# A change to a kernel

A Trainium2 kernel in raw Bass. Each change is traced through the code before it is run; then its result is given, and at the end why.

## The inputs

The reference program's inputs, by name, type and shape:

~~~text
dense_ctx: float32 [1024, 16]
ids: int32 [1024, 32]
tbl_0: float32 [12500, 16]
tbl_1: float32 [1250, 16]
tbl_2: float32 [12500, 16]
tbl_3: float32 [125000, 16]
tbl_4: float32 [12500, 16]
tbl_5: float32 [1250, 16]
tbl_6: float32 [1250, 16]
tbl_7: float32 [1000, 16]
tbl_8: float32 [1000, 16]
tbl_9: float32 [1250, 16]
tbl_10: float32 [12500, 16]
tbl_11: float32 [12500, 16]
tbl_12: float32 [125000, 16]
tbl_13: float32 [125000, 16]
tbl_14: float32 [1250, 16]
tbl_15: float32 [12500, 16]
tbl_16: float32 [12500, 16]
tbl_17: float32 [125000, 16]
tbl_18: float32 [1250, 16]
tbl_19: float32 [1000, 16]
tbl_20: float32 [1000, 16]
tbl_21: float32 [125000, 16]
tbl_22: float32 [125000, 16]
tbl_23: float32 [125000, 16]
tbl_24: float32 [125000, 16]
tbl_25: float32 [1000, 16]
tbl_26: float32 [12500, 16]
tbl_27: float32 [125000, 16]
tbl_28: float32 [12500, 16]
tbl_29: float32 [1250, 16]
tbl_30: float32 [125000, 16]
tbl_31: float32 [1000, 16]
W_top1: float32 [208, 512]
b_top1: float32 [512]
W_top2: float32 [512, 256]
b_top2: float32 [256]
W_top3: float32 [256, 1]
L0_rec_W0: float32 [32, 32, 64]
L0_rec_W1: float32 [32, 64, 64]
L0_rec_W2: float32 [32, 64, 64]
~~~

## The kernel

This version passes the check below.

~~~python
from contextlib import ExitStack
import concourse.bass as bass
from concourse import mybir
F32 = mybir.dt.float32
I32 = mybir.dt.int32
ALU = mybir.AluOpType
ACT = mybir.ActivationFunctionType
AX_X = mybir.AxisListType.X
P = 128
BATCH = 1024
FIELDS = 32
DIM = 16
MAPS = 64
DENSE = 16
HID1, HID2 = 512, 256
ROWS = [12500, 1250, 12500, 125000, 12500, 1250, 1250, 1000, 1000, 1250, 12500, 12500, 125000, 125000, 1250,
        12500, 12500, 125000, 1250, 1000, 1000, 125000, 125000, 125000, 125000, 1000, 12500, 125000, 12500,
        1250, 125000, 1000]
COLS = BATCH * DIM
HALF = 512
PAIR = 2 * HALF
ROWS_OF = [32, 32] + [64] * 15
STEPS = len(ROWS_OF)
FIRST_ROW = [sum(ROWS_OF[:s]) for s in range(STEPS + 1)]
QUART = P // FIELDS
GATHERS_OF = [n // QUART for n in ROWS_OF]
GATHERS = max(GATHERS_OF)
TILES = FIELDS * MAPS // P
SHIFT = [13, 14, 15, 16] + list(range(1, 13))
LOW = 4
GROUP = 2
X0_ROWS = FIELDS + max(SHIFT)
SLOTS = 24
RING = 4
POOL_RING = 4
POOL_OF = {0: (0, 0), STEPS - 2: (5, 4), STEPS - 1: (5, 4)}
POOL_COUNT = [POOL_OF.get(s, (3, 3)) for s in range(STEPS)]
POOL_BEFORE = {0: [], 3: [2, 3, 5], 4: [2, 3, 4, 5], 5: [2, 3, 4, 5, 5]}
GATHERS_AFTER = {1: [1, 1, 8], 2: [1, 1, 4]}
def columns(s):
    return slice(DIM * FIRST_ROW[s], DIM * FIRST_ROW[s + 1])
def width(s):
    return DIM * ROWS_OF[s]
def half(s):
    return width(s) // 2
def pool_tiles(s, l):
    return list(range(TILES - POOL_COUNT[s][l - 1], TILES)) if l else []
def groups_of(s, l):
    tiles = list(range(TILES - POOL_COUNT[s][l - 1])) if l else list(range(LOW))
    return [tiles[i:i + GROUP] for i in range(0, len(tiles), GROUP)]
STAGES = [(0, 0)] + [x for s in range(STEPS) for x in ((s, 1), (s + 1, 0), (s, 2)) if x[0] < STEPS]
NUMBER = {x: n for n, x in enumerate(STAGES)}
def before(x):
    return sum(len(groups_of(*y)) for y in STAGES[:NUMBER[x]])
def after(x):
    return before(x) + len(groups_of(*x))
def pool_before(x):
    return sum(len(pool_tiles(*y)) for y in STAGES[:NUMBER[x]])
def pool_after(x):
    return pool_before(x) + len(pool_tiles(*x))
LAST = STEPS - 1
CHUNKS = [(0, 5), (5, 9), (9, 13), (13, 16), (16, 17)]
FINAL = len(CHUNKS) - 1
TURN = {end: c for c, (_, end) in enumerate(CHUNKS[:FINAL])}
CHUNK_ROWS = [FIRST_ROW[end] - FIRST_ROW[a] for a, end in CHUNKS]
CHUNK_B = max(CHUNK_ROWS)
def runs(c):
    a, end = CHUNKS[c]
    cuts = [a] + [s for s in range(a + 1, end) if ROWS_OF[s] != ROWS_OF[s - 1]] + [end]
    return list(zip(cuts, cuts[1:]))
def inputs_after(c):
    return sum(2 * 3 * len(runs(i)) for i in range(c + 1)) - (2 if c == FINAL else 0)
H1_TILES, H2_TILES = HID1 // P, HID2 // P
BANKS_OF_CHUNK = 4
PIECES_OF_CHUNK = H1_TILES + H2_TILES + 1
def summed2_after(s):
    return FIRST_ROW[min(s + 1, LAST)] // 2 + (1 if s == LAST else 0)
def slot(s, j):
    return (TILES * s + j) % SLOTS
def cin_tower_kernel(nc, table, ids, id_offset, dense_t, w0_a, w0_b, w0_sq, w1, w2,
                     wt1_a, wt1_b, bt1, wt2, bt2, wt3, x0_rows, out):
    with ExitStack() as ctx:
        def sb(name, shape, dt=F32):
            return ctx.enter_context(nc.sbuf_tensor(name, shape, dt))
        def psum(name, shape):
            return ctx.enter_context(nc.psum_tensor(name, shape, F32))
        def sem(name):
            return ctx.enter_context(nc.semaphore(name))
        ids_sb = sb("ids_sb", [P, BATCH // QUART], I32)
        off_sb = sb("off_sb", [P, 1], I32)
        row_sb = sb("row_sb", [P, BATCH // QUART], I32)
        emb = sb("emb", [P, 2, GATHERS * DIM])
        w0s_sb = sb("w0s_sb", [P, LOW, MAPS])
        wsq_sb = sb("wsq_sb", [P, MAPS])
        w1_sb = sb("w1_sb", [P, TILES, MAPS])
        w2_sb = sb("w2_sb", [P, TILES, MAPS])
        x0g = sb("x0g", [P, PAIR])
        x0bc = sb("x0bc", [P, SLOTS, PAIR])
        prod = sb("prod", [P, RING, GROUP, PAIR])
        squares = sb("squares", [P, PAIR])
        pool_prod = sb("pool_prod", [P, POOL_RING, PAIR])
        x1_sb = sb("x1_sb", [P, PAIR])
        x2_sb = sb("x2_sb", [P, PAIR])
        relu = sb("relu", [P, 3, HALF])
        z = sb("z", [P, 3, BATCH // 2])
        zt_a = sb("zt_a", [P, CHUNK_B])
        zt_b = sb("zt_b", [MAPS + DENSE, BATCH])
        wt1a_sb = sb("wt1a_sb", [P, HID1])
        wt1b_sb = sb("wt1b_sb", [MAPS + DENSE, HID1])
        wt2_sb = sb("wt2_sb", [P, H1_TILES, HID2])
        h1 = sb("h1", [P, H1_TILES, CHUNK_B])
        h2 = sb("h2", [P, H2_TILES, CHUNK_B])
        y_sb = sb("y_sb", [1, CHUNK_B])
        wt3_sb = sb("wt3_sb", [P, HID2 // P])
        bt1_sb = sb("bt1_sb", [P, HID1 // P])
        bt2_sb = sb("bt2_sb", [P, HID2 // P])
        w0a_in = pool_prod[:, 0, 0:LOW * MAPS].rearrange("p (t k) -> p t k", k=MAPS)
        w0b_in = pool_prod[:, 1, 0:LOW * MAPS].rearrange("p (t k) -> p t k", k=MAPS)
        wsq_in = pool_prod[:, 2, 0:MAPS]
        y_ps = [psum(f"y{i}_ps", [P, HALF]) for i in range(2)]
        x1_ps = psum("x1_ps", [P, 2, HALF])
        x2_ps = psum("x2_ps", [P, 2, HALF])
        x0g_ps = psum("x0g_ps", [P, 2, HALF])
        final_ps = [x0g_ps[:, 0, :], x0g_ps[:, 1, :], x1_ps[:, 0, :], x1_ps[:, 1, :]]
        ids_in = sem("ids_in")
        weights_in = sem("weights_in")
        mlp_in = sem("mlp_in")
        rows_done = sem("rows_done")
        gathered = [sem(f"gathered{i}") for i in range(2)]
        scratch_out = [sem(f"scratch_out{i}") for i in range(2)]
        x0g_in = sem("x0g_in")
        bc_in = [sem(f"bc_in{g}") for g in range(TILES // GROUP)]
        w0_ready = sem("w0_ready")
        x0g_placed = sem("x0g_placed")
        squared = sem("squared")
        squares_used = sem("squares_used")
        products = sem("products")
        products_used = sem("products_used")
        pool_products = sem("pool_products")
        pool_products_used = sem("pool_products_used")
        spread_done = [sem(f"spread{l}_done") for l in range(2)]
        copied = [sem(f"copied{l}") for l in range(2)]
        relu_done = [sem(f"relu{l}_done") for l in range(3)]
        summed = [sem(f"summed{l}") for l in range(3)]
        zt_ready = sem("zt_ready")
        zt_last = sem("zt_last")
        mlp_mm = sem("mlp_mm")
        mlp_act = sem("mlp_act")
        stored = sem("stored")
        def y_bank(x):
            return y_ps[NUMBER[x] % 2]
        block = ctx.enter_context(nc.Block())
        @block.sync
        def _(sp):
            def store_rows(s):
                turn, cols = s % 2, columns(s)
                sp.wait_ge(gathered[turn], 16 * sum(GATHERS_OF[turn:s + 1:2]))
                for a, b in ((0, FIELDS), (FIELDS, X0_ROWS)):
                    sp.dma_start(x0_rows[a:b, cols].rearrange("f (q c) -> f q c", q=QUART),
                                 emb[0:QUART * (b - a), turn, 0:DIM * GATHERS_OF[s]]).then_inc(scratch_out[turn], 16)
            def load_x0g(s):
                if s > 0:
                    sp.wait_ge(x0g_placed, s)
                    sp.wait_ge(squared, s)
                rows = bass.AP(x0_rows.tensor, DIM * FIRST_ROW[s],
                               [[COLS, FIELDS], [QUART * COLS, QUART], [1, width(s)]])
                sp.dma_start(x0g[:, 0:width(s)], rows).then_inc(x0g_in, 16)
            def wait_free(k):
                s, j = divmod(k, TILES)
                if j in pool_tiles(s, 2):
                    sp.wait_ge(pool_products, pool_before((s, 2)) + pool_tiles(s, 2).index(j) + 1)
                else:
                    sp.wait_ge(products, before((s, 2)) + j // GROUP + 1)
            def load_tiles(s):
                for j in range(TILES):
                    k = TILES * s + j
                    if k >= SLOTS:
                        wait_free(k - SLOTS)
                    rows = x0_rows[SHIFT[j]:SHIFT[j] + FIELDS, columns(s)].unsqueeze(1).to_broadcast(
                        [FIELDS, QUART, width(s)])
                    sp.dma_start(x0bc[:, slot(s, j), 0:width(s)], rows).then_inc(bc_in[j // GROUP], 16)
            sp.dma_start(ids_sb[:], ids).then_inc(ids_in, 16)
            sp.dma_start(off_sb[:], id_offset).then_inc(ids_in, 16)
            for dst, src in ((w0a_in, w0_a), (w0b_in, w0_b), (wsq_in, w0_sq), (w1_sb[:], w1), (w2_sb[:], w2)):
                sp.dma_start(dst, src).then_inc(weights_in, 16)
            for s in range(STEPS):
                store_rows(s)
                sp.wait_ge(scratch_out[s % 2], 32 * (s // 2 + 1))
                load_x0g(s)
                load_tiles(s)
                if s == 1:
                    for dst, src in ((wt1a_sb[:], wt1_a), (wt1b_sb[:], wt1_b), (wt2_sb[:], wt2), (wt3_sb[:], wt3),
                                     (bt1_sb[:], bt1), (bt2_sb[:], bt2), (zt_b[MAPS:, :], dense_t)):
                        sp.dma_start(dst, src).then_inc(mlp_in, 16)
            sp.wait_ge(stored, 16 * len(CHUNKS))
        @block.gpsimd
        def _(pool):
            def gather(s, a, b):
                turn = s % 2
                if a == 0 and s >= 2:
                    pool.wait_ge(scratch_out[turn], 32 * (s // 2))
                for n in range(a, b):
                    at = FIRST_ROW[s] // QUART + n
                    pool.indirect_dma_start(emb[:, turn, DIM * n:DIM * (n + 1)], None, table,
                                            bass.IndirectOffsetOnAxis(row_sb[:, at:at + 1], 0)
                                            ).then_inc(gathered[turn], 16)
            def layer(s, l, x):
                if not pool_tiles(s, l):
                    return
                gathers = GATHERS_AFTER[l]
                done = 0 if l == 1 else sum(GATHERS_AFTER[1])
                pool.wait_ge(copied[l - 1], 4 * (s + 1))
                for k, j in enumerate(pool_tiles(s, l)):
                    pool.wait_ge(bc_in[j // GROUP], 32 * (s + 1))
                    n = pool_before((s, l)) + k
                    if n >= POOL_RING:
                        pool.wait_ge(pool_products_used, n - POOL_RING + 1)
                    pool.tensor_tensor(pool_prod[:, n % POOL_RING, 0:width(s)], x0bc[:, slot(s, j), 0:width(s)],
                                       x[:, 0:width(s)], ALU.mult).then_inc(pool_products, 1)
                    if s + 2 < STEPS:
                        gather(s + 2, done, done + gathers[k])
                        done += gathers[k]
            pool.wait_ge(ids_in, 32)
            for cols in (slice(0, GATHERS_OF[0]), slice(GATHERS_OF[0], BATCH // QUART)):
                pool.tensor_tensor(row_sb[:, cols], ids_sb[:, cols],
                                   off_sb[:].to_broadcast([P, cols.stop - cols.start]), ALU.add).then_inc(rows_done, 1)
            pool.wait_ge(rows_done, 1)
            gather(0, 0, GATHERS_OF[0])
            pool.wait_ge(rows_done, 2)
            gather(1, 0, GATHERS_OF[1])
            gather(2, 0, GATHERS_OF[2])
            pool.wait_ge(w0_ready, 2)
            for s in range(STEPS):
                layer(s, 1, x1_sb)
                layer(s, 2, x2_sb)
        @block.vector
        def _(dve):
            def product(s, n, group, x, h=None):
                if n >= RING and h != 1:
                    dve.wait_ge(products_used, n - RING + 1)
                at, count = slot(s, group[0]), len(group)
                halves = slice(0, 2) if h is None else slice(h, h + 1)
                out, left = (t.rearrange("p t (h c) -> p t h c", h=2)[:, :, halves, :]
                             for t in (prod[:, n % RING, 0:count, 0:width(s)], x0bc[:, at:at + count, 0:width(s)]))
                right = x[:, halves, 0:half(s)].unsqueeze(1).to_broadcast(list(left.shape))
                made = dve.tensor_tensor(out, left, right, ALU.mult)
                if h != 0:
                    made.then_inc(products, 1)
            def layer0(s):
                dve.wait_ge(x0g_placed, s + 1)
                for g, group in enumerate(groups_of(s, 0)):
                    dve.wait_ge(bc_in[g], 32 * (s + 1))
                    product(s, before((s, 0)) + g, group, x0g_ps)
            def layer(s, l, x):
                for g, group in enumerate(groups_of(s, l)):
                    if l == 1:
                        dve.wait_ge(bc_in[g], 32 * (s + 1))
                    n = before((s, l)) + g
                    if g == 0:
                        for h in range(2):
                            dve.wait_ge(spread_done[l - 1], 4 * s + 2 * h + 2)
                            product(s, n, group, x, h)
                    else:
                        product(s, n, group, x)
            def sums(s, l):
                if l == 2:
                    dve.wait_ge(relu_done[2], summed2_after(LAST))
                else:
                    dve.wait_ge(relu_done[l], s + 1)
                dve.tensor_reduce(z[:, l, FIRST_ROW[s] // 2:FIRST_ROW[s + 1] // 2],
                                  relu[:, l, 0:half(s)].rearrange("p (b d) -> p b d", d=DIM), AX_X,
                                  ALU.add).then_inc(summed[l], 1)
            def last_input():
                dve.wait_ge(summed[2], 1)
                for h in range(2):
                    rows = ROWS_OF[LAST] // 2
                    at = FIRST_ROW[LAST] + rows * h
                    dve.tensor_copy(zt_b[0:MAPS, at:at + rows],
                                    z[MAPS * h:MAPS * (h + 1), 2, FIRST_ROW[LAST] // 2:]).then_inc(zt_last, 1)
            dve.wait_ge(weights_in, 16 * 5)
            dve.tensor_tensor(w0s_sb[:], w0a_in, w0b_in, ALU.add).then_inc(w0_ready, 1)
            dve.tensor_scalar(wsq_sb[:], wsq_in, 1.0 / QUART, None, ALU.mult).then_inc(w0_ready, 1)
            layer0(0)
            for s in range(STEPS):
                layer(s, 1, x1_ps)
                if s < LAST:
                    layer0(s + 1)
                sums(s, 0)
                layer(s, 2, x2_ps)
                sums(s, 1)
            sums(LAST, 2)
            last_input()
        @block.scalar
        def _(act):
            def place_x0g(s):
                act.wait_ge(x0g_in, 16 * (s + 1))
                if s > 0:
                    act.wait_ge(products, after((s - 1, 0)))
                act.activation(x0g_ps[:, :, 0:half(s)], x0g[:, 0:width(s)].rearrange("p (h c) -> p h c", h=2),
                               ACT.Copy).then_inc(x0g_placed, 1)
            def square(s):
                if s > 0:
                    act.wait_ge(squares_used, s)
                act.activation(squares[:, 0:width(s)], x0g[:, 0:width(s)], ACT.Square).then_inc(squared, 1)
            def finish(s, l, x=None, x_sb=None):
                ps = y_bank((s, l))
                act.wait_ge(products_used, after((s, l)))
                if x is not None:
                    for h in range(2):
                        for copy in range(2):
                            act.activation(x[MAPS * copy:MAPS * (copy + 1), h, 0:half(s)],
                                           ps[MAPS * h:MAPS * (h + 1), 0:half(s)], ACT.Relu
                                           ).then_inc(spread_done[l], 1)
                if l == 2 and s < LAST:
                    for b in range(ROWS_OF[s] // 2):
                        cols, at = slice(DIM * b, DIM * (b + 1)), FIRST_ROW[s] // 2 + b
                        act.activation(relu[:, l, cols], ps[:, cols], ACT.Relu,
                                       accum_out=z[:, l, at:at + 1]).then_inc(relu_done[l], 1)
                    return
                if s > 0 and l < 2:
                    act.wait_ge(summed[l], s)
                act.activation(relu[:, l, 0:half(s)], ps[:, 0:half(s)], ACT.Relu).then_inc(relu_done[l], 1)
                if x is not None:
                    act.wait_ge(relu_done[l], s + 1)
                    for h in range(2):
                        for copy in range(2):
                            act.activation(x_sb[MAPS * copy:MAPS * (copy + 1), half(s) * h:half(s) * (h + 1)],
                                           relu[MAPS * h:MAPS * (h + 1), l, 0:half(s)], ACT.Copy
                                           ).then_inc(copied[l], 1)
            def mlp_input(c, layers):
                first = FIRST_ROW[CHUNKS[c][0]]
                for l in layers:
                    if l == 2:
                        act.wait_ge(relu_done[2], summed2_after(CHUNKS[c][1] - 1))
                    else:
                        act.wait_ge(summed[l], CHUNKS[c][1])
                    for a, end in runs(c):
                        rows = slice(FIRST_ROW[a], FIRST_ROW[end])
                        dst = zt_b[0:MAPS, rows] if l == 2 else (
                            zt_a[MAPS * l:MAPS * (l + 1), rows.start - first:rows.stop - first])
                        dst = dst.rearrange("p (s h b) -> p s h b", s=end - a, h=2)
                        for h in range(2):
                            src = z[MAPS * h:MAPS * (h + 1), l, rows.start // 2:rows.stop // 2]
                            act.activation(dst[:, :, h, :], src.rearrange("p (s b) -> p s b", s=end - a),
                                           ACT.Copy).then_inc(zt_ready, 1)
            def hidden1(c):
                n = CHUNK_ROWS[c]
                for j in range(H1_TILES):
                    act.wait_ge(mlp_mm, BANKS_OF_CHUNK * c + (j + 1 if c == FINAL else j // 2 + 1))
                    ps = final_ps[j][:, 0:n] if c == FINAL else x0g_ps[:, j // 2, CHUNK_B * (j % 2):][:, 0:n]
                    act.activation(h1[:, j, 0:n], ps, ACT.Relu, bias=bt1_sb[:, j:j + 1]).then_inc(mlp_act, 1)
            def hidden2(c):
                n = CHUNK_ROWS[c]
                for j in range(H2_TILES):
                    act.wait_ge(mlp_mm, BANKS_OF_CHUNK * c + (H1_TILES + j + 1 if c == FINAL else 3))
                    ps = final_ps[j][:, 0:n] if c == FINAL else x0g_ps[:, 0, CHUNK_B * j:][:, 0:n]
                    act.activation(h2[:, j, 0:n], ps, ACT.Relu, bias=bt2_sb[:, j:j + 1]).then_inc(mlp_act, 1)
            def output(c):
                n, first = CHUNK_ROWS[c], FIRST_ROW[CHUNKS[c][0]]
                act.wait_ge(mlp_mm, BANKS_OF_CHUNK * c + (H1_TILES + H2_TILES + 1 if c == FINAL else 4))
                if c > 0:
                    act.wait_ge(stored, 16 * c)
                ps = final_ps[2] if c == FINAL else x0g_ps[:, 1, :]
                act.activation(y_sb[:, 0:n], ps[0:1, 0:n], ACT.Copy).then_inc(mlp_act, 1)
                act.wait_ge(mlp_act, PIECES_OF_CHUNK * (c + 1))
                act.dma_start(out[first:first + n, :].rearrange("b o -> o b"),
                              y_sb[:, 0:n]).then_inc(stored, 16)
            place_x0g(0)
            square(0)
            finish(0, 0, x1_ps, x1_sb)
            for s in range(STEPS):
                if s - 1 in TURN:
                    hidden2(TURN[s - 1])
                    output(TURN[s - 1])
                if s in TURN:
                    mlp_input(TURN[s], range(3))
                if s < LAST:
                    place_x0g(s + 1)
                    square(s + 1)
                finish(s, 1, x2_ps, x2_sb)
                if s < LAST:
                    finish(s + 1, 0, x1_ps, x1_sb)
                if s in TURN:
                    hidden1(TURN[s])
                if s == LAST:
                    hidden2(TURN[s])
                    output(TURN[s])
                    mlp_input(FINAL, range(2))
                finish(s, 2)
            hidden1(FINAL)
            hidden2(FINAL)
            output(FINAL)
        @block.tensor
        def _(pe):
            def contract(s, ps, w, moving, first, final):
                for h in range(2):
                    made = pe.matmul(ps[MAPS * h:MAPS * (h + 1), 0:half(s)], w,
                                     moving[:, half(s) * h:half(s) * (h + 1)], start=first, stop=final)
                return made
            def wait_bank(x):
                n = NUMBER[x]
                if n >= 2:
                    s, l = STAGES[n - 2]
                    pe.wait_ge(relu_done[l], summed2_after(s) if l == 2 else s + 1)
            def layer0(s):
                wait_bank((s, 0))
                ps = y_bank((s, 0))
                pe.wait_ge(squared, s + 1)
                contract(s, ps, wsq_sb[:], squares[:], True, False).then_inc(squares_used, 1)
                groups = groups_of(s, 0)
                for g, group in enumerate(groups):
                    n = before((s, 0)) + g
                    pe.wait_ge(products, n + 1)
                    for i, t in enumerate(group):
                        made = contract(s, ps, w0s_sb[:, t, :], prod[:, n % RING, i, :], False, t == LOW - 1)
                    made.then_inc(products_used, 1)
            def layer(s, l, w, between={}):
                wait_bank((s, l))
                ps = y_bank((s, l))
                groups, tiles = groups_of(s, l), pool_tiles(s, l)
                for g, group in enumerate(groups):
                    if g in between:
                        between[g]()
                    for k, t in enumerate(tiles):
                        if POOL_BEFORE[len(tiles)][k] == g:
                            n = pool_before((s, l)) + k
                            pe.wait_ge(pool_products, n + 1)
                            contract(s, ps, w[:, t, :], pool_prod[:, n % POOL_RING, :], False,
                                     False).then_inc(pool_products_used, 1)
                    n = before((s, l)) + g
                    pe.wait_ge(products, n + 1)
                    last = g == len(groups) - 1
                    for i, t in enumerate(group):
                        made = contract(s, ps, w[:, t, :], prod[:, n % RING, i, :], g == i == 0,
                                        last and i == len(group) - 1)
                    made.then_inc(products_used, 1)
            def hidden1(c):
                n, first = CHUNK_ROWS[c], FIRST_ROW[CHUNKS[c][0]]
                b = slice(first, first + n)
                pe.wait_ge(zt_ready, inputs_after(c))
                for j in range(H1_TILES):
                    ps, out_f = x0g_ps[:, j // 2, CHUNK_B * (j % 2):][:, 0:n], slice(P * j, P * (j + 1))
                    pe.matmul(ps, wt1a_sb[:, out_f], zt_a[:, 0:n], start=True, stop=False)
                    made = pe.matmul(ps, wt1b_sb[:, out_f], zt_b[:, b], start=False, stop=True)
                    if j % 2 == 1:
                        made.then_inc(mlp_mm, 1)
            def hidden2(c):
                n = CHUNK_ROWS[c]
                pe.wait_ge(mlp_act, PIECES_OF_CHUNK * c + H1_TILES)
                for j in range(H2_TILES):
                    for k in range(H1_TILES):
                        made = pe.matmul(x0g_ps[:, 0, CHUNK_B * j:][:, 0:n], wt2_sb[:, k, P * j:P * (j + 1)],
                                         h1[:, k, 0:n], start=k == 0, stop=k == H1_TILES - 1)
                made.then_inc(mlp_mm, 1)
            def output(c):
                n = CHUNK_ROWS[c]
                pe.wait_ge(mlp_act, PIECES_OF_CHUNK * c + H1_TILES + H2_TILES)
                for k in range(H2_TILES):
                    made = pe.matmul(x0g_ps[0:1, 1, 0:n], wt3_sb[:, k:k + 1], h2[:, k, 0:n], start=k == 0,
                                     stop=k == H2_TILES - 1)
                made.then_inc(mlp_mm, 1)
            def last_chunk():
                n, b = ROWS_OF[LAST], slice(FIRST_ROW[LAST], BATCH)
                pe.wait_ge(zt_ready, inputs_after(FINAL))
                pe.wait_ge(mlp_act, PIECES_OF_CHUNK * FINAL)
                for j in range(H1_TILES):
                    pe.matmul(final_ps[j][:, 0:n], wt1a_sb[:, P * j:P * (j + 1)], zt_a[:, 0:n], start=True, stop=False)
                pe.wait_ge(zt_last, 2)
                for j in range(H1_TILES):
                    pe.matmul(final_ps[j][:, 0:n], wt1b_sb[:, P * j:P * (j + 1)], zt_b[:, b], start=False,
                              stop=True).then_inc(mlp_mm, 1)
                pe.wait_ge(mlp_act, PIECES_OF_CHUNK * FINAL + H1_TILES)
                for j in range(H2_TILES):
                    for k in range(H1_TILES):
                        made = pe.matmul(final_ps[j][:, 0:n], wt2_sb[:, k, P * j:P * (j + 1)], h1[:, k, 0:n],
                                         start=k == 0, stop=k == H1_TILES - 1)
                    made.then_inc(mlp_mm, 1)
                pe.wait_ge(mlp_act, PIECES_OF_CHUNK * FINAL + H1_TILES + H2_TILES)
                for k in range(H2_TILES):
                    made = pe.matmul(final_ps[2][0:1, 0:n], wt3_sb[:, k:k + 1], h2[:, k, 0:n], start=k == 0,
                                     stop=k == H2_TILES - 1)
                made.then_inc(mlp_mm, 1)
            pe.wait_ge(weights_in, 16 * 5)
            pe.wait_ge(w0_ready, 2)
            layer0(0)
            for s in range(STEPS):
                layer(s, 1, w1_sb, {1: lambda: output(TURN[s - 1])} if s - 1 in TURN else {})
                if s < LAST:
                    layer0(s + 1)
                if s in TURN:
                    pe.wait_ge(mlp_in, 16 * 7)
                    hidden1(TURN[s])
                if s == LAST:
                    layer(s, 2, w2_sb, {2: lambda: hidden2(TURN[s]), 4: lambda: output(TURN[s])})
                else:
                    layer(s, 2, w2_sb)
                    if s in TURN:
                        hidden2(TURN[s])
            last_chunk()
def kernel(**inputs):
    import numpy as np
    import concourse.bacc as bacc
    from concourse.bass_utils import run_bass_kernel_spmd
    get = {k: np.asarray(v) for k, v in inputs.items()}
    w0 = get["L0_rec_W0"]
    p = np.arange(P)[:, None]
    left = (p // QUART + np.array(SHIFT)[None, :]) % FIELDS
    maps = np.broadcast_to(p % MAPS, left.shape)
    right = np.broadcast_to((p // QUART + QUART * (p % QUART)) % FIELDS, left.shape)
    low, other = left[:, :LOW], right[:, :LOW]
    twice = (low - other) % FIELDS == FIELDS // 2
    offsets = np.concatenate([[0], np.cumsum(ROWS)[:-1]]).astype(np.int32)
    arrays = {
        "table": np.concatenate([get[f"tbl_{f}"] for f in range(FIELDS)], axis=0),
        "ids": np.concatenate([get["ids"].T[:, FIRST_ROW[s]:FIRST_ROW[s + 1]].reshape(P, -1) for s in range(STEPS)],
                              axis=1),
        "id_offset": np.repeat(offsets, QUART)[:, None],
        "dense_t": get["dense_ctx"].T,
        "w0_a": w0[low, other],
        "w0_b": np.where(twice[:, :, None], np.zeros_like(w0[0, 0]), w0[other, low]),
        "w0_sq": w0[right[:, 0], right[:, 0]],
        "w1": get["L0_rec_W1"][left, maps],
        "w2": get["L0_rec_W2"][left, maps],
        "wt1_a": get["W_top1"][0:P],
        "wt1_b": get["W_top1"][P:],
        "bt1": get["b_top1"].reshape(HID1 // P, P).T,
        "wt2": get["W_top2"].reshape(HID1 // P, P, HID2).transpose(1, 0, 2),
        "bt2": get["b_top2"].reshape(HID2 // P, P).T,
        "wt3": get["W_top3"].reshape(HID2 // P, P).T,
    }
    arrays = {k: np.ascontiguousarray(a) for k, a in arrays.items()}
    nc = bacc.Bacc("TRN2", target_bir_lowering=False, num_devices=1)
    args = [nc.dram_tensor(k, a.shape, mybir.dt.from_np(a.dtype), kind="ExternalInput").ap()
            for k, a in arrays.items()]
    x0_rows = nc.dram_tensor("x0_rows", [X0_ROWS, COLS], F32, kind="Internal").ap()
    out = nc.dram_tensor("out", [BATCH, 1], F32, kind="ExternalOutput").ap()
    cin_tower_kernel(nc, *args, x0_rows, out)
    r = run_bass_kernel_spmd(nc, [arrays], core_ids=[0])
    return r.results[0]["out"]
~~~

## The check

Each version is built for the chip and then run in the instruction-level simulator with its race detector on. The run must end, and the outputs must be finite and agree with the reference within bounds. A version can fail by a data race, a semaphore race, a deadlock, NaN or inf, wrong values, a read of memory that it has not written, or a refusal by the build. The simulator fills memory that was never written with NaN and refuses most reads of bytes that still belong to an earlier tile.

## Change 1, to the kernel above

~~~diff
--- before.py
+++ after.py
@@ -19,7 +19,7 @@
 COLS = BATCH * DIM
 HALF = 512
 PAIR = 2 * HALF
-ROWS_OF = [32, 32] + [64] * 15
+ROWS_OF = [64] * 16
 STEPS = len(ROWS_OF)
 FIRST_ROW = [sum(ROWS_OF[:s]) for s in range(STEPS + 1)]
 QUART = P // FIELDS
@@ -33,7 +33,7 @@
 SLOTS = 24
 RING = 4
 POOL_RING = 4
-POOL_OF = {0: (0, 0), STEPS - 2: (5, 4), STEPS - 1: (5, 4)}
+POOL_OF = {STEPS - 2: (5, 4), STEPS - 1: (5, 4)}
 POOL_COUNT = [POOL_OF.get(s, (3, 3)) for s in range(STEPS)]
 POOL_BEFORE = {0: [], 3: [2, 3, 5], 4: [2, 3, 4, 5], 5: [2, 3, 4, 5, 5]}
 GATHERS_AFTER = {1: [1, 1, 8], 2: [1, 1, 4]}
@@ -59,9 +59,13 @@
 def pool_after(x):
     return pool_before(x) + len(pool_tiles(*x))
 LAST = STEPS - 1
-CHUNKS = [(0, 5), (5, 9), (9, 13), (13, 16), (16, 17)]
+CHUNKS = [(0, 4), (4, 8), (8, 12), (12, 15), (15, 16)]
 FINAL = len(CHUNKS) - 1
-TURN = {end: c for c, (_, end) in enumerate(CHUNKS[:FINAL])}
+FIRST_A, FIRST_B, SECOND_A, SECOND_B, THIRD = range(5)
+PIECES = {}
+for c, (_, end) in enumerate(CHUNKS[:FINAL]):
+    for piece in (FIRST_A, FIRST_B, SECOND_A, SECOND_B, THIRD):
+        PIECES.setdefault(min(end + min(piece, SECOND_B), LAST), []).append((c, piece))
 CHUNK_ROWS = [FIRST_ROW[end] - FIRST_ROW[a] for a, end in CHUNKS]
 CHUNK_B = max(CHUNK_ROWS)
 def runs(c):
@@ -71,8 +75,10 @@
 def inputs_after(c):
     return sum(2 * 3 * len(runs(i)) for i in range(c + 1)) - (2 if c == FINAL else 0)
 H1_TILES, H2_TILES = HID1 // P, HID2 // P
-BANKS_OF_CHUNK = 4
+SIGNALS_OF_CHUNK = 5
 PIECES_OF_CHUNK = H1_TILES + H2_TILES + 1
+def taken_before(s):
+    return sum(2 if piece in (FIRST_A, FIRST_B) else 1 for i in range(s) for _, piece in PIECES.get(i, []))
 def summed2_after(s):
     return FIRST_ROW[min(s + 1, LAST)] // 2 + (1 if s == LAST else 0)
 def slot(s, j):
@@ -228,7 +234,6 @@
             gather(0, 0, GATHERS_OF[0])
             pool.wait_ge(rows_done, 2)
             gather(1, 0, GATHERS_OF[1])
-            gather(2, 0, GATHERS_OF[2])
             pool.wait_ge(w0_ready, 2)
             for s in range(STEPS):
                 layer(s, 1, x1_sb)
@@ -296,6 +301,9 @@
                 act.wait_ge(x0g_in, 16 * (s + 1))
                 if s > 0:
                     act.wait_ge(products, after((s - 1, 0)))
+                taken = taken_before(s - 1)
+                if taken > 0:
+                    act.wait_ge(mlp_act, taken)
                 act.activation(x0g_ps[:, :, 0:half(s)], x0g[:, 0:width(s)].rearrange("p (h c) -> p h c", h=2),
                                ACT.Copy).then_inc(x0g_placed, 1)
             def square(s):
@@ -343,53 +351,56 @@
                             src = z[MAPS * h:MAPS * (h + 1), l, rows.start // 2:rows.stop // 2]
                             act.activation(dst[:, :, h, :], src.rearrange("p (s b) -> p s b", s=end - a),
                                            ACT.Copy).then_inc(zt_ready, 1)
-            def hidden1(c):
-                n = CHUNK_ROWS[c]
-                for j in range(H1_TILES):
-                    act.wait_ge(mlp_mm, BANKS_OF_CHUNK * c + (j + 1 if c == FINAL else j // 2 + 1))
-                    ps = final_ps[j][:, 0:n] if c == FINAL else x0g_ps[:, j // 2, CHUNK_B * (j % 2):][:, 0:n]
-                    act.activation(h1[:, j, 0:n], ps, ACT.Relu, bias=bt1_sb[:, j:j + 1]).then_inc(mlp_act, 1)
-            def hidden2(c):
-                n = CHUNK_ROWS[c]
-                for j in range(H2_TILES):
-                    act.wait_ge(mlp_mm, BANKS_OF_CHUNK * c + (H1_TILES + j + 1 if c == FINAL else 3))
-                    ps = final_ps[j][:, 0:n] if c == FINAL else x0g_ps[:, 0, CHUNK_B * j:][:, 0:n]
-                    act.activation(h2[:, j, 0:n], ps, ACT.Relu, bias=bt2_sb[:, j:j + 1]).then_inc(mlp_act, 1)
-            def output(c):
+            def hidden1(c, j, signal, ps):
+                act.wait_ge(mlp_mm, SIGNALS_OF_CHUNK * c + signal)
+                act.activation(h1[:, j, 0:CHUNK_ROWS[c]], ps, ACT.Relu, bias=bt1_sb[:, j:j + 1]).then_inc(mlp_act, 1)
+            def hidden2(c, j, signal, ps):
+                act.wait_ge(mlp_mm, SIGNALS_OF_CHUNK * c + signal)
+                act.activation(h2[:, j, 0:CHUNK_ROWS[c]], ps, ACT.Relu, bias=bt2_sb[:, j:j + 1]).then_inc(mlp_act, 1)
+            def output(c, signal, ps):
                 n, first = CHUNK_ROWS[c], FIRST_ROW[CHUNKS[c][0]]
-                act.wait_ge(mlp_mm, BANKS_OF_CHUNK * c + (H1_TILES + H2_TILES + 1 if c == FINAL else 4))
+                act.wait_ge(mlp_mm, SIGNALS_OF_CHUNK * c + signal)
                 if c > 0:
                     act.wait_ge(stored, 16 * c)
-                ps = final_ps[2] if c == FINAL else x0g_ps[:, 1, :]
-                act.activation(y_sb[:, 0:n], ps[0:1, 0:n], ACT.Copy).then_inc(mlp_act, 1)
+                act.activation(y_sb[:, 0:n], ps, ACT.Copy).then_inc(mlp_act, 1)
                 act.wait_ge(mlp_act, PIECES_OF_CHUNK * (c + 1))
-                act.dma_start(out[first:first + n, :].rearrange("b o -> o b"),
-                              y_sb[:, 0:n]).then_inc(stored, 16)
+                act.dma_start(out[first:first + n, :].rearrange("b o -> o b"), y_sb[:, 0:n]).then_inc(stored, 16)
+            def take(c, piece):
+                n = CHUNK_ROWS[c]
+                if piece in (FIRST_A, FIRST_B):
+                    for j in range(2):
+                        hidden1(c, 2 * piece + j, piece + 1, x0g_ps[:, piece, CHUNK_B * j:CHUNK_B * j + n])
+                elif piece in (SECOND_A, SECOND_B):
+                    j = piece - SECOND_A
+                    hidden2(c, j, piece + 1, x0g_ps[:, j, 0:n])
+                else:
+                    output(c, piece + 1, x0g_ps[0:1, 1, 0:n])
+            def last_chunk():
+                n = CHUNK_ROWS[FINAL]
+                for j in range(H1_TILES):
+                    hidden1(FINAL, j, j + 1, final_ps[j][:, 0:n])
+                for j in range(H2_TILES):
+                    hidden2(FINAL, j, H1_TILES + j + 1, final_ps[j][:, 0:n])
+                output(FINAL, H1_TILES + H2_TILES + 1, final_ps[2][0:1, 0:n])
             place_x0g(0)
             square(0)
             finish(0, 0, x1_ps, x1_sb)
             for s in range(STEPS):
-                if s - 1 in TURN:
-                    hidden2(TURN[s - 1])
-                    output(TURN[s - 1])
-                if s in TURN:
-                    mlp_input(TURN[s], range(3))
+                for c, piece in PIECES.get(s, []):
+                    if piece == FIRST_A:
+                        mlp_input(c, range(3))
                 if s < LAST:
                     place_x0g(s + 1)
                     square(s + 1)
                 finish(s, 1, x2_ps, x2_sb)
                 if s < LAST:
                     finish(s + 1, 0, x1_ps, x1_sb)
-                if s in TURN:
-                    hidden1(TURN[s])
+                for c, piece in PIECES.get(s, []):
+                    take(c, piece)
                 if s == LAST:
-                    hidden2(TURN[s])
-                    output(TURN[s])
                     mlp_input(FINAL, range(2))
                 finish(s, 2)
-            hidden1(FINAL)
-            hidden2(FINAL)
-            output(FINAL)
+            last_chunk()
         @block.tensor
         def _(pe):
             def contract(s, ps, w, moving, first, final):
@@ -419,8 +430,8 @@
                 ps = y_bank((s, l))
                 groups, tiles = groups_of(s, l), pool_tiles(s, l)
                 for g, group in enumerate(groups):
-                    if g in between:
-                        between[g]()
+                    for c, piece in between.get(g, []):
+                        mlp(c, piece)
                     for k, t in enumerate(tiles):
                         if POOL_BEFORE[len(tiles)][k] == g:
                             n = pool_before((s, l)) + k
@@ -434,30 +445,29 @@
                         made = contract(s, ps, w[:, t, :], prod[:, n % RING, i, :], g == i == 0,
                                         last and i == len(group) - 1)
                     made.then_inc(products_used, 1)
-            def hidden1(c):
+            def mlp(c, piece):
                 n, first = CHUNK_ROWS[c], FIRST_ROW[CHUNKS[c][0]]
-                b = slice(first, first + n)
-                pe.wait_ge(zt_ready, inputs_after(c))
-                for j in range(H1_TILES):
-                    ps, out_f = x0g_ps[:, j // 2, CHUNK_B * (j % 2):][:, 0:n], slice(P * j, P * (j + 1))
-                    pe.matmul(ps, wt1a_sb[:, out_f], zt_a[:, 0:n], start=True, stop=False)
-                    made = pe.matmul(ps, wt1b_sb[:, out_f], zt_b[:, b], start=False, stop=True)
-                    if j % 2 == 1:
-                        made.then_inc(mlp_mm, 1)
-            def hidden2(c):
-                n = CHUNK_ROWS[c]
-                pe.wait_ge(mlp_act, PIECES_OF_CHUNK * c + H1_TILES)
-                for j in range(H2_TILES):
+                if piece in (FIRST_A, FIRST_B):
+                    if piece == FIRST_A:
+                        pe.wait_ge(zt_ready, inputs_after(c))
+                        if c > 0:
+                            pe.wait_ge(mlp_act, PIECES_OF_CHUNK * c)
+                    for j in range(2):
+                        ps = x0g_ps[:, piece, CHUNK_B * j:CHUNK_B * j + n]
+                        out_f = slice(P * (2 * piece + j), P * (2 * piece + j + 1))
+                        pe.matmul(ps, wt1a_sb[:, out_f], zt_a[:, 0:n], start=True, stop=False)
+                        made = pe.matmul(ps, wt1b_sb[:, out_f], zt_b[:, first:first + n], start=False, stop=True)
+                elif piece in (SECOND_A, SECOND_B):
+                    j = piece - SECOND_A
+                    pe.wait_ge(mlp_act, PIECES_OF_CHUNK * c + H1_TILES)
                     for k in range(H1_TILES):
-                        made = pe.matmul(x0g_ps[:, 0, CHUNK_B * j:][:, 0:n], wt2_sb[:, k, P * j:P * (j + 1)],
+                        made = pe.matmul(x0g_ps[:, j, 0:n], wt2_sb[:, k, P * j:P * (j + 1)],
                                          h1[:, k, 0:n], start=k == 0, stop=k == H1_TILES - 1)
-                made.then_inc(mlp_mm, 1)
-            def output(c):
-                n = CHUNK_ROWS[c]
-                pe.wait_ge(mlp_act, PIECES_OF_CHUNK * c + H1_TILES + H2_TILES)
-                for k in range(H2_TILES):
-                    made = pe.matmul(x0g_ps[0:1, 1, 0:n], wt3_sb[:, k:k + 1], h2[:, k, 0:n], start=k == 0,
-                                     stop=k == H2_TILES - 1)
+                else:
+                    pe.wait_ge(mlp_act, PIECES_OF_CHUNK * c + H1_TILES + H2_TILES)
+                    for k in range(H2_TILES):
+                        made = pe.matmul(x0g_ps[0:1, 1, 0:n], wt3_sb[:, k:k + 1], h2[:, k, 0:n], start=k == 0,
+                                         stop=k == H2_TILES - 1)
                 made.then_inc(mlp_mm, 1)
             def last_chunk():
                 n, b = ROWS_OF[LAST], slice(FIRST_ROW[LAST], BATCH)
@@ -484,18 +494,20 @@
             pe.wait_ge(w0_ready, 2)
             layer0(0)
             for s in range(STEPS):
-                layer(s, 1, w1_sb, {1: lambda: output(TURN[s - 1])} if s - 1 in TURN else {})
+                layer(s, 1, w1_sb)
                 if s < LAST:
                     layer0(s + 1)
-                if s in TURN:
-                    pe.wait_ge(mlp_in, 16 * 7)
-                    hidden1(TURN[s])
-                if s == LAST:
-                    layer(s, 2, w2_sb, {2: lambda: hidden2(TURN[s]), 4: lambda: output(TURN[s])})
-                else:
-                    layer(s, 2, w2_sb)
-                    if s in TURN:
-                        hidden2(TURN[s])
+                between = {}
+                for c, piece in PIECES.get(s, []):
+                    if c == piece == 0:
+                        pe.wait_ge(mlp_in, 16 * 7)
+                    if piece == THIRD:
+                        between.setdefault(4, []).append((c, piece))
+                    elif piece in (SECOND_A, SECOND_B) and (c, FIRST_B) in PIECES[s]:
+                        between.setdefault(2, []).append((c, piece))
+                    else:
+                        mlp(c, piece)
+                layer(s, 2, w2_sb, between)
             last_chunk()
 def kernel(**inputs):
     import numpy as np
~~~

### Trace

1. The hunks, in order.
   - `ROWS_OF = [64] * 16`: STEPS 16, LAST 15; every width is 1024.
   - `POOL_OF` loses its entry for step 0, so that step has three Pool tiles per layer.
   - `CHUNKS` gets new bounds. `TURN` becomes `PIECES`, with five pieces per chunk.
   - `SIGNALS_OF_CHUNK = 5` replaces `BANKS_OF_CHUNK`; `taken_before` is new.
   - The early `gather(2, 0, GATHERS_OF[2])` is gone (`emb`, `gathered[0]`).
   - `place_x0g` waits on `mlp_act` before it writes `x0g_ps`.
   - ScalarE's MLP is split into `take(c, piece)` plus `last_chunk`; it touches `x0g_ps`, `h1`, `h2`, `y_sb`, `mlp_act`.
   - `between` holds lists of pieces. TensorE's `mlp(c, piece)` writes `x0g_ps` and increments `mlp_mm`; `FIRST_A` gets a `mlp_act` wait.
   - The TensorE main loop places the pieces around layer 2.

2. Sizes. FIRST_ROW[s] = 64s. CHUNK_ROWS is 256, 256, 256, 192, 64, and CHUNK_B is 256. Two outputs of 256 fp32 fill one 2 KiB bank exactly. Buffers keep their sizes, since GATHERS is still 16 and CHUNK_B was 256 before (32+32+3*64).

3. Is step 2 gathered in full without the removed call? `GATHERS_AFTER` gives 1+1+8 in layer 1 and 1+1+4 in layer 2, that is 16 = 64/4. Step 0 now has three Pool tiles in each layer, so `gather(2, 0, 1)` through `gather(2, 12, 16)` all run. The first trip waits `scratch_out[0] >= 32`, which `store_rows(0)` supplies after 16*16 on `gathered[0]`. At s=13 the same split fills step 15; steps 14 and 15 gather nothing. Coverage is complete.

4. Pool at step 0 writes `pool_prod` slots 0 to 2, where the inputs `w0a_in`, `w0b_in` and `wsq_in` live. `pool.wait_ge(w0_ready, 2)` stands before the layer loop, and VectorE increments it on the two instructions that read them. That overwrite is ordered.

5. Placement of the pieces, from `min(end + min(piece, SECOND_B), LAST)`.
   - c=0, end 4: steps 4, 5, 6, 7, 7.
   - c=1, end 8: steps 8, 9, 10, 11, 11.
   - c=2, end 12: steps 12, 13, 14, 15, 15.
   - c=3, end 15: all five at step 15.

   So PIECES[15] = (2,SECOND_B), (2,THIRD), (3,FIRST_A), (3,FIRST_B), (3,SECOND_A), (3,SECOND_B), (3,THIRD).

6. Could `place_x0g` overwrite a result that ScalarE has not read? At step 5 it runs `place_x0g(6)`, with `taken_before(5)` counting steps 0 to 4: only (0,FIRST_A), so 2. ScalarE has taken those two tiles at the end of step 4, and the wait makes them complete. In the other direction, TensorE's pieces at step 4 follow `layer0(5)`, which waited for every product of layer 0 of step 5, so VectorE has finished reading `x0g_ps`. These hand-overs are closed both ways.

7. Do the inputs outlive the split? `zt_a` for chunk 0 is read at steps 4 and 5; the next `mlp_input` comes at step 8. ScalarE took both FIRST pieces by step 5, after `mlp_mm` signals that follow those matmuls. Each `runs(c)` is one run, so `inputs_after` gives 6, 12, 18, 24, then 28; ScalarE produces 6 per chunk and 4 for the final one before the VectorE copies. The counts agree.

8. A middle trip, step 7. TensorE runs `mlp(0, SECOND_B)` at once, because (0,FIRST_B) is not in PIECES[7]. It waits `mlp_act >= 4` and brings `mlp_mm` to 4. THIRD goes to `between[4]`; layer 2 has 13 tiles, 7 groups, so group 4 exists. Before finishing layer 2, ScalarE waits for `mlp_mm >= 5`. Does that block the groups ahead of it? Groups 0 to 3 need `spread_done[1]`, `copied[1]` and the bank release, all given in `finish(7, 1)`, which precedes `take`. Thus TensorE reaches group 4 and sees `mlp_act >= 6` from the two second-layer activations. It issues output; `mlp_act` becomes 7. Step 8's FIRST_A for c=1 then waits `7 * 1`, already obtainable. Step 7 makes progress, and steps 11 and 12 follow the same pattern, reaching 14.

9. The last trip, step 15, on TensorE. The loop over PIECES[15] runs before `layer(s, 2, w2_sb, between)`.
   - (2,SECOND_B): (2,FIRST_B) is not in PIECES[15], so `mlp(2, 3)` is issued now; its wait is 18, met by chunk 2's four first-layer activations. `mlp_mm` becomes 14.
   - (2,THIRD): `between.setdefault(4, []).append((c, piece))`. Nothing is issued.
   - (3,FIRST_A): the else branch calls `mlp(3, 0)` at once. It waits `zt_ready >= 24`, then `pe.wait_ge(mlp_act, PIECES_OF_CHUNK * c)` = 7*3 = 21.

10. What can `mlp_act` hold there? Chunks 0 and 1 give 14. Chunk 2 gives four from `hidden1` and, after `mlp_mm` 14, the second from `hidden2` at step 15, with the first from step 14: 20. The 21st is the `activation` in `output(2, ...)`. It stands behind `act.wait_ge(mlp_mm, 5 * 2 + 5)` = 15. Signal 15 is the increment of `mlp(2, THIRD)`, which TensorE issues only in `between[4]` of layer 2, after `mlp(3, 0)`.

11. Is there another source of the missing count? ScalarE's order in `take` is also (2,SECOND_B), (2,THIRD), (3,FIRST_A), so no chunk 3 activation can come early. Only `hidden1`, `hidden2` and `output` on ScalarE increment `mlp_act`. TensorE sits at 20 < 21 and ScalarE at 14 < 15. The cycle has no exit: `finish(15, 2)` and `last_chunk` never run, and SP's final `stored >= 80` is not reached.

12. Could anything stop the run sooner? The `mlp_in` wait precedes the first piece at step 4. `h1` for c=3 would be overwritten only after the blocked point. `y_sb` reuse keeps `stored >= 16 * c`. Operands of the new matmuls stay within one bank and ScalarE reads PSUM legally. No earlier fault appears in steps 0 to 14.

13. The finding is a circular wait at step 15, certain on every schedule because it follows from program order and counts alone. The forecast is that the kernel builds and works through the earlier chunks. It should then hang with TensorE waiting for `mlp_act` 21 and ScalarE for `mlp_mm` 15.

Verdict before the run: it deadlocks (chance of passing: 3 in 100).

### Result

The version deadlocked.

~~~text
DeadlockException: Deadlock detected!
simulate(): machine quiescent with 43 timeline(s) still parked — deadlock:
  core 0 I-2607: parked on SemWait { wait: SyncWait { sync_type: semaphore, id: 122, ant_name: Some("products_used"), wait_mode: sem_ge_imm, wait_value: Some(247), wait_reg: None }, receive_overhead_ns: 7 }
  core 0 I-3666: parked on SemWait { wait: SyncWait { sync_type: semaphore, id: 137, ant_name: Some("mlp_mm"), wait_mode: sem_ge_imm, wait_value: Some(15), wait_reg: None }, receive_overhead_ns: 4 }
  core 0 I-5341: parked on SemWait { wait: SyncWait { sync_type: semaphore, id: 138, ant_name: Some("mlp_act"), wait_mode: sem_ge_imm, wait_value: Some(21), wait_reg: None }, receive_overhead_ns: 29 }
[cut]
~~~

## Trying a fix

Steps 9 to 11 hold: `mlp_act` 21 is TensorE's wait in `mlp(3, FIRST_A)`, `mlp_mm` 15 ScalarE's in `output(2, ...)`. Wait 247 is VectorE's for layer 2's first group. The repair must issue (2,THIRD) before chunk 3's `FIRST_A`; deferral elsewhere is harmless. The message is cut.

~~~diff
--- before.py
+++ after.py
@@ -502,5 +502,5 @@
                     if c == piece == 0:
                         pe.wait_ge(mlp_in, 16 * 7)
-                    if piece == THIRD:
+                    if piece == THIRD and (c + 1, FIRST_A) not in PIECES[s]:
                         between.setdefault(4, []).append((c, piece))
                     elif piece in (SECOND_A, SECOND_B) and (c, FIRST_B) in PIECES[s]:
~~~

At step 15 TensorE issues signal 14, waits for 20, and gives signal 15; ScalarE's output brings 21, so chunk 3 starts. Its second-layer and output pieces stay at groups 2 and 4 of six, with waits 25 and 27. ScalarE takes all of them before `finish(15, 2)`, and `last_chunk` finds 28. Bank reuse stays behind these waits. The remaining risk is a race or value fault in the final steps, which the deadlock hid. Chance of passing: 93 in 100.

The patched version passed the check.

The pass confirms that issuing (2, THIRD) directly before chunk 3's `FIRST_A` cures the cycle; the patched version was not run on a chip. The new condition changes the placement only at step 15. It gives up running that output piece between groups of layer 2, which now starts behind it. By the same counts, placing chunk 2's last pieces at step 14, where `PIECES` is built, should break the cycle too. No run tested the other hunks alone.

## Why change 1 failed

The rule comes from the code: on an engine that issues in order, an instruction may not wait for a count that needs a later instruction of the same engine. A deferred piece becomes a later one.

Before the change no step held the pieces of two chunks. Chunk 2 ended at 13, so its output was issued inside layer 1 of step 14, two steps before `hidden1` of chunk 3.

On a chip (not run) the same unsatisfiable waits would hang; the Trainium skill's page on debugging hangs lists them as a cause.

The trace in hindsight. The forecast was right, and steps 9 and 10 decided it. The message prints both values that step 13 predicted.

The result settles that the build accepts the version and that no race or unwritten read stopped the run before the cycle. The later pass supports the hand-overs of `x0g_ps` in step 6, the moved gathers in step 3 and the Pool overwrite in step 4, since the patched version leaves those lines alone. The trace named no second fault, and the pass showed none.

To carry over. When pipeline pieces are rescheduled with a clamp to the last step, list each piece per step with its position on both engines. Check that no piece issued at once waits on a count that a piece deferred in the same step must supply.
